# A change to a kernel

A Trainium2 kernel in raw Bass. Each change is traced through the code before it is run; then its result is given, and at the end why.

## The inputs

From the reference program:

~~~python
kernel_name = 'mk_xattn_seq_d2_seqx_r2_1d3305'
~~~

The reference program's inputs, by name, type and shape:

~~~text
x: float32 [16, 512, 512]
ctx_1024: float32 [16, 120, 512]
L0_xattn_W_q: float32 [512, 128]
L0_xattn_W_k: float32 [512, 128]
L0_xattn_W_v: float32 [512, 128]
L0_xattn_W_o: float32 [128, 512]
L0_xattn_w1: float32 [512, 512]
L0_xattn_b1: float32 [512]
L0_xattn_w2: float32 [512, 512]
L0_xattn_b2: float32 [512]
~~~

## The kernel

This version passes the check below.

~~~python
import concourse.bass as bass
from concourse import mybir
from concourse.alu_op_type import AluOpType
from contextlib import ExitStack
BATCHES, QUERIES, DIM, KEYS = 16, 512, 512, 120
HEADS, HEAD_DIM = 8, 16
PART = 128
CHUNKS = DIM // PART
TILES = QUERIES // PART
PROJ = HEADS * HEAD_DIM
HALF = HEADS // 2
SCALE = HEAD_DIM ** -0.5
PAIRS = HEADS // 2
PAIR_ROWS = 2 * HEAD_DIM
STACK = 3 * PAIR_ROWS
STACK_MAX = STACK + HEADS
HEAD_ORDER = [0, 2, 4, 6, 1, 3, 5, 7]
def cross_attention_ffn_attention(nc, xT_d, ctx_d, ctxT_d, wq_d, wk_d, wv_d, wo_d, w1T_d, b1_d, w2T_d, b2_d,
                                  ident_d, pair_rows_d, max_rows_d, outT_d):
    fp32, fp32r = mybir.dt.float32, mybir.dt.float32r
    ACT, AX = mybir.ActivationFunctionType, mybir.AxisListType
    ADD, SUB, MULT = AluOpType.add, AluOpType.subtract, AluOpType.mult
    with ExitStack() as ctx:
        def sb(name, shape, dt=fp32):
            return ctx.enter_context(nc.sbuf_tensor(name, shape, dt))
        def bank(name):
            return ctx.enter_context(nc.psum_tensor(name, [PART, 512], fp32))
        def sem(name):
            return ctx.enter_context(nc.semaphore(name))
        def split(name, shape):
            return sb(name + "_hi", shape, fp32r), sb(name + "_lo", shape, fp32r)
        wk = sb("wk", [PART, CHUNKS, PROJ])
        wv = sb("wv", [PART, CHUNKS, PROJ])
        wq = sb("wq", [PART, CHUNKS, PROJ])
        wo = sb("wo", [PROJ, DIM])
        wq_hi, wq_lo = split("wq", [PART, CHUNKS, PROJ])
        wo_hi, wo_lo = split("wo", [PROJ, DIM])
        w1T_hi, w1T_lo = split("w1T", [PART, CHUNKS, DIM])
        w2T_hi, w2T_lo = split("w2T", [PART, CHUNKS, DIM])
        b1 = sb("b1", [PART, CHUNKS])
        b2 = sb("b2", [PART, CHUNKS])
        ident = sb("ident", [PART, PART])
        pair_rows = sb("pair_rows", [STACK, 2])
        max_rows = sb("max_rows", [PART, HEADS])
        ones_cols = sb("ones_cols", [KEYS, 2, 32])
        xT = [sb(f"xT{p}", [PART, CHUNKS, QUERIES]) for p in range(2)]
        keysT = [sb(f"keysT{p}", [PART, CHUNKS, KEYS]) for p in range(2)]
        keys = [sb(f"keys{p}", [KEYS, DIM]) for p in range(2)]
        xT_hi, xT_lo = split("xT", [PART, CHUNKS, QUERIES])
        keys_hi, keys_lo = split("keys", [KEYS, DIM])
        k_parts = sb("k_parts", [STACK, PAIRS, KEYS], fp32r)
        k_stack = sb("k_stack", [PART, HEADS, KEYS], fp32r)
        v_half = sb("v_half", [KEYS, HEADS, 32])
        q_stack = sb("q_stack", [PART, PAIRS, QUERIES], fp32r)
        neg_max = sb("neg_max", [PART, TILES, STACK_MAX])
        probs = sb("probs", [KEYS, HEADS, QUERIES])
        inv_sum = sb("inv_sum", [PROJ, QUERIES])
        attnT = sb("attnT", [PROJ, QUERIES])
        attnT_hi, attnT_lo = split("attnT", [PROJ, QUERIES])
        x1T = sb("x1T", [PART, CHUNKS, QUERIES])
        x1T_hi, x1T_lo = split("x1T", [PART, CHUNKS, QUERIES])
        hT = sb("hT", [PART, 2, QUERIES])
        hT_hi, hT_lo = split("hT", [PART, CHUNKS, QUERIES])
        x2T = sb("x2T", [PART, CHUNKS, QUERIES])
        late_neg_max = sb("late_neg_max", [PART, TILES])
        late_probs = sb("late_probs", [PART, TILES, KEYS])
        late_sum = sb("late_sum", [PART, TILES])
        late_inv = sb("late_inv", [PART, TILES])
        late_norm = sb("late_norm", [PART, TILES, KEYS])
        late_probsT_hi, late_probsT_lo = split("late_probsT", [KEYS, QUERIES])
        outT = sb("outT", [PART, CHUNKS, QUERIES])
        w1T, w2T = x2T, outT
        late = [bank(f"late{i}") for i in range(2)]
        early = [bank(f"early{i}") for i in range(4)]
        numer = bank("numer")
        denom = bank("denom")
        masks_loaded = sem("masks_loaded")
        kv_weights_loaded = sem("kv_weights_loaded")
        wq_loaded = sem("wq_loaded")
        weights_loaded = sem("weights_loaded")
        x_loaded = [sem(f"x_loaded{p}") for p in range(2)]
        keysT_loaded = [sem(f"keysT_loaded{p}") for p in range(2)]
        keys_loaded = [sem(f"keys_loaded{p}") for p in range(2)]
        out_stored = sem("out_stored")
        pool_zeroed = sem("pool_zeroed")
        pool_ready = sem("pool_ready")
        dve_ready = sem("dve_ready")
        wq_split = sem("wq_split")
        wo_split = sem("wo_split")
        w1_split = sem("w1_split")
        w2_split = sem("w2_split")
        x_rounded = sem("x_rounded")
        x_split = sem("x_split")
        kv_mm = sem("kv_mm")
        k_rounded = sem("k_rounded")
        k_split = sem("k_split")
        v_copied = sem("v_copied")
        k_built = sem("k_built")
        q_mm = sem("q_mm")
        q_rounded = sem("q_rounded")
        q_split = sem("q_split")
        q_stacked = sem("q_stacked")
        rank_mm = sem("rank_mm")
        max_done = sem("max_done")
        maxT_mm = sem("maxT_mm")
        max_stacked = sem("max_stacked")
        score_mm = sem("score_mm")
        exp_done = sem("exp_done")
        pv_mm = sem("pv_mm")
        inv_done = sem("inv_done")
        attn_done = sem("attn_done")
        attn_rounded = sem("attn_rounded")
        attn_split = sem("attn_split")
        wo_mm = sem("wo_mm")
        x1_done = sem("x1_done")
        x1_rounded = sem("x1_rounded")
        x1_split = sem("x1_split")
        up_mm = sem("up_mm")
        h_rounded = sem("h_rounded")
        h_split = sem("h_split")
        down_mm = sem("down_mm")
        x2_done = sem("x2_done")
        late_score_mm = sem("late_score_mm")
        late_max_done = sem("late_max_done")
        late_exp_done = sem("late_exp_done")
        late_inv_done = sem("late_inv_done")
        late_norm_done = sem("late_norm_done")
        late_T_mm = sem("late_T_mm")
        late_T_rounded = sem("late_T_rounded")
        late_T_split = sem("late_T_split")
        keys_rounded = sem("keys_rounded")
        keys_split = sem("keys_split")
        out_mm = sem("out_mm")
        out_done = sem("out_done")
        block = ctx.enter_context(nc.Block())
        def run_steps(engine, step):
            step(-1, 1, has_late=False)
            step(0, 0, first=True)
            with engine.Fori(0, BATCHES // 2 - 2) as pair:
                step(pair, 1)
                step(pair + 1, 0)
            step(BATCHES // 2 - 2, 1)
            step(BATCHES // 2 - 1, 0, has_next=False)
            step(BATCHES // 2 - 1, 1, has_early=False)
        @block.sync
        def _(sp):
            def load(b, p):
                sp.dma_start(keysT[p][:, :, :], ctxT_d[bass.ds(b, 1)].rearrange("o p c k -> p (o c) k")).then_inc(keysT_loaded[p], 16)
                sp.dma_start(xT[p][:, :, :], xT_d[bass.ds(b, 1)].rearrange("o p c q -> p (o c) q")).then_inc(x_loaded[p], 16)
                sp.dma_start(keys[p][:, :], ctx_d[bass.ds(b, 1)].rearrange("o k d -> k (o d)")).then_inc(keys_loaded[p], 16)
            sp.dma_start(wk[:, :, :], wk_d).then_inc(kv_weights_loaded, 16)
            sp.dma_start(wv[:, :, :], wv_d).then_inc(kv_weights_loaded, 16)
            load(0, 0)
            sp.dma_start(wq[:, :, :], wq_d).then_inc(wq_loaded, 16)
            sp.dma_start(pair_rows[:, :], pair_rows_d).then_inc(masks_loaded, 16)
            sp.dma_start(max_rows[:, :], max_rows_d).then_inc(masks_loaded, 16)
            sp.dma_start(ident[:, :], ident_d).then_inc(weights_loaded, 16)
            sp.dma_start(wo[:, :], wo_d).then_inc(weights_loaded, 16)
            sp.dma_start(b1[:, :], b1_d).then_inc(weights_loaded, 16)
            sp.dma_start(b2[:, :], b2_d).then_inc(weights_loaded, 16)
            sp.dma_start(w1T[:, :, :], w1T_d).then_inc(weights_loaded, 16)
            sp.dma_start(w2T[:, :, :], w2T_d).then_inc(weights_loaded, 16)
            load(1, 1)
            def step(pair, p, loads=True):
                b = 2 * pair + p
                if loads:
                    sp.wait_ge(x1_done, CHUNKS * b + CHUNKS)
                    sp.dma_start(xT[p][:, :, :], xT_d[bass.ds(b + 2, 1)].rearrange("o p c q -> p (o c) q")).then_inc(x_loaded[p], 16)
                    sp.wait_ge(late_score_mm, b + 1)
                    sp.dma_start(keysT[p][:, :, :], ctxT_d[bass.ds(b + 2, 1)].rearrange("o p c k -> p (o c) k")).then_inc(keysT_loaded[p], 16)
                for c in range(CHUNKS):
                    sp.wait_ge(out_done, CHUNKS * b + c + 1)
                    sp.dma_start(outT_d[bass.ds(b, 1), :, c, :].rearrange("o p q -> p (o q)"), outT[:, c, :]).then_inc(out_stored, 16)
                if loads:
                    sp.dma_start(keys[p][:, :], ctx_d[bass.ds(b + 2, 1)].rearrange("o k d -> k (o d)")).then_inc(keys_loaded[p], 16)
            step(0, 0)
            with sp.Fori(0, BATCHES // 2 - 2) as pair:
                step(pair, 1)
                step(pair + 1, 0)
            step(BATCHES // 2 - 2, 1)
            step(BATCHES // 2 - 1, 0, loads=False)
            step(BATCHES // 2 - 1, 1, loads=False)
            sp.wait_ge(out_stored, 16 * CHUNKS * BATCHES)
        @block.gpsimd
        def _(pool):
            nc.gpsimd.memset(v_half[:, :, :], 0.0)
            nc.gpsimd.memset(ones_cols[:, :, :], 0.0).then_inc(pool_zeroed, 1)
            pool.wait_ge(pool_zeroed, 1)
            nc.gpsimd.memset(ones_cols[:, 0, 0:16], 1.0)
            nc.gpsimd.memset(ones_cols[:, 1, 16:32], 1.0)
            pool.wait_ge(masks_loaded, 32)
            nc.gpsimd.tensor_copy(k_stack[:, :, :], max_rows[:, :].unsqueeze(2).to_broadcast([PART, HEADS, KEYS])).then_inc(pool_ready, 1)
            pool.wait_ge(pool_ready, 1)
            def split_x(n, p):
                pool.wait_ge(x_rounded, n + 1)
                nc.gpsimd.tensor_tensor(xT_lo[:, :, :], xT[p][:, :, :], xT_hi[:, :, :].bitcast(fp32), SUB).then_inc(x_split, 1)
                pool.wait_ge(x_split, n + 1)
            def step(pair, p, has_late=True, has_early=True, first=False, has_next=True):
                b = 2 * pair + p
                a = b + 1
                if has_early:
                    pool.wait_ge(k_split, a + 1)
                    stack = k_stack[0:STACK, :, :].rearrange("r (pair odd) k -> r pair odd k", odd=2)
                    for odd in range(2):
                        rows = pair_rows[:, odd:odd + 1].unsqueeze(2).to_broadcast([STACK, PAIRS, KEYS])
                        nc.gpsimd.tensor_tensor(stack[:, :, odd, :], k_parts[:, :, :].bitcast(fp32), rows, MULT).then_inc(k_built, 1)
                        pool.wait_ge(k_built, 2 * a + odd + 1)
                if has_early and has_next:
                    split_x(a + 1, p)
                if not has_late:
                    pool.wait_ge(weights_loaded, 16 * 6)
                    pool.wait_ge(weights_loaded, 16 * 6)
                    nc.gpsimd.tensor_copy(w2T_hi[:, :, :], w2T[:, :, :]).then_inc(w2_split, 1)
                    pool.wait_ge(w2_split, 1)
                    nc.gpsimd.tensor_tensor(w2T_lo[:, :, :], w2T[:, :, :], w2T_hi[:, :, :].bitcast(fp32), SUB).then_inc(w2_split, 1)
                    pool.wait_ge(w2_split, 2)
                if has_late:
                    pool.wait_ge(keys_rounded, b + 1)
                    nc.gpsimd.tensor_tensor(keys_lo[:, :], keys[p][:, :], keys_hi[:, :].bitcast(fp32), SUB).then_inc(keys_split, 1)
                    pool.wait_ge(keys_split, b + 1)
            run_steps(pool, step)
        @block.scalar
        def _(act):
            act.wait_ge(weights_loaded, 16 * 6)
            act.wait_ge(pool_ready, 1)
            def step(pair, p, has_late=True, has_early=True, first=False, has_next=True):
                b = 2 * pair + p
                a = b + 1
                def round_k():
                    act.wait_ge(kv_mm, a + 1)
                    for pair_ in range(PAIRS):
                        last = nc.scalar.copy(k_parts[0:PAIR_ROWS, pair_, :], numer[PAIR_ROWS * pair_:PAIR_ROWS * (pair_ + 1), 0:KEYS])
                    last.then_inc(k_rounded, 1)
                def copy_v():
                    halves = early[0][0:KEYS, 0:PROJ].rearrange("k (pair odd d) -> k pair odd d", odd=2, d=HEAD_DIM)
                    pairs = v_half[:, :, :].rearrange("k (pair odd) c -> k pair odd c", odd=2)
                    nc.scalar.copy(pairs[:, :, 0, 0:HEAD_DIM], halves[:, :, 0, :])
                    nc.scalar.copy(pairs[:, :, 1, HEAD_DIM:2 * HEAD_DIM], halves[:, :, 1, :]).then_inc(v_copied, 1)
                def round_q():
                    act.wait_ge(q_mm, a + 1)
                    for pair_ in range(PAIRS):
                        nc.scalar.copy(q_stack[0:PAIR_ROWS, pair_, :], denom[PAIR_ROWS * pair_:PAIR_ROWS * (pair_ + 1), :]).then_inc(q_rounded, 1)
                def relu(c):
                    act.wait_ge(up_mm, CHUNKS * b + c + 1)
                    if c >= 2 or not first:
                        act.wait_ge(h_split, CHUNKS * b + c - 1)
                    nc.scalar.activation(hT[:, c % 2, :], late[c % 2][:, :], ACT.Relu, bias=b1[:, c:c + 1])
                    nc.scalar.activation(hT_hi[:, c, :], late[c % 2][:, :], ACT.Relu, bias=b1[:, c:c + 1]).then_inc(h_rounded, 1)
                def stack_maxima():
                    act.wait_ge(maxT_mm, a + 1)
                    for half in range(2):
                        nc.scalar.copy(q_stack[STACK:STACK_MAX, 2 * half:2 * half + 2, :],
                                       numer[STACK:STACK_MAX, :].unsqueeze(1).to_broadcast([HEADS, 2, QUERIES])).then_inc(max_stacked, 1)
                def exp(i):
                    act.wait_ge(score_mm, HEADS * a + i + 1)
                    nc.scalar.activation(probs[:, HEAD_ORDER[i], :], early[i % 4][0:KEYS, :], ACT.Exp, scale=SCALE).then_inc(exp_done, 1)
                def late_exps():
                    act.wait_ge(late_max_done, b + 1)
                    for t in range(TILES):
                        nc.scalar.activation(late_probs[:, t, :], late[0][:, t * KEYS:(t + 1) * KEYS], ACT.Exp,
                                             bias=late_neg_max[:, t:t + 1], accum_out=late_sum[:, t:t + 1]).then_inc(late_exp_done, 1)
                def round_late_probsT():
                    act.wait_ge(late_T_mm, b + 1)
                    nc.scalar.copy(late_probsT_hi[:, :], late[1][0:KEYS, :]).then_inc(late_T_rounded, 1)
                def round_attn():
                    act.wait_ge(attn_done, a + 1)
                    nc.scalar.copy(attnT_hi[:, :], attnT[:, :]).then_inc(attn_rounded, 1)
                def round_x1(c):
                    act.wait_ge(x1_done, CHUNKS * a + c + 1)
                    nc.scalar.copy(x1T_hi[:, c, :], x1T[:, c, :]).then_inc(x1_rounded, 1)
                if has_early:
                    round_q()
                    round_k()
                    copy_v()
                if has_late:
                    for c in range(CHUNKS):
                        relu(c)
                if has_early:
                    stack_maxima()
                    for i in range(HEADS):
                        exp(i)
                    round_attn()
                if has_late:
                    late_exps()
                if has_early:
                    for c in range(CHUNKS):
                        round_x1(c)
                if has_late:
                    round_late_probsT()
            run_steps(act, step)
        @block.vector
        def _(dve):
            nc.vector.memset(neg_max[:, :, :], 0.0).then_inc(dve_ready, 1)
            dve.wait_ge(dve_ready, 1)
            dve.wait_ge(wq_loaded, 16)
            nc.vector.tensor_copy(wq_hi[:, :, :], wq[:, :, :]).then_inc(wq_split, 1)
            dve.wait_ge(wq_split, 1)
            nc.vector.tensor_tensor(wq_lo[:, :, :], wq[:, :, :], wq_hi[:, :, :].bitcast(fp32), SUB).then_inc(wq_split, 1)
            dve.wait_ge(x_loaded[0], 16)
            nc.vector.tensor_copy(xT_hi[:, :, :], xT[0][:, :, :]).then_inc(x_rounded, 1)
            dve.wait_ge(x_rounded, 1)
            nc.vector.tensor_tensor(xT_lo[:, :, :], xT[0][:, :, :], xT_hi[:, :, :].bitcast(fp32), SUB).then_inc(x_split, 1)
            dve.wait_ge(weights_loaded, 16 * 6)
            nc.vector.tensor_copy(wo_hi[:, :], wo[:, :]).then_inc(wo_split, 1)
            dve.wait_ge(wo_split, 1)
            nc.vector.tensor_tensor(wo_lo[:, :], wo[:, :], wo_hi[:, :].bitcast(fp32), SUB).then_inc(wo_split, 1)
            def step(pair, p, has_late=True, has_early=True, first=False, has_next=True):
                b = 2 * pair + p
                a = b + 1
                pa = 1 - p
                def split_k():
                    dve.wait_ge(k_rounded, a + 1)
                    for pair_ in range(PAIRS):
                        nc.vector.tensor_tensor(k_parts[2 * PAIR_ROWS:STACK, pair_, :], numer[PAIR_ROWS * pair_:PAIR_ROWS * (pair_ + 1), 0:KEYS],
                                                k_parts[0:PAIR_ROWS, pair_, :].bitcast(fp32), SUB)
                    nc.vector.tensor_copy(k_parts[PAIR_ROWS:2 * PAIR_ROWS, :, :].bitcast(fp32),
                                          k_parts[0:PAIR_ROWS, :, :].bitcast(fp32)).then_inc(k_split, 1)
                def split_q():
                    for pair_ in range(PAIRS):
                        dve.wait_ge(q_rounded, PAIRS * a + pair_ + 1)
                        last = nc.vector.tensor_tensor(q_stack[PAIR_ROWS:2 * PAIR_ROWS, pair_, :], denom[PAIR_ROWS * pair_:PAIR_ROWS * (pair_ + 1), :],
                                                       q_stack[0:PAIR_ROWS, pair_, :].bitcast(fp32), SUB)
                    last.then_inc(q_split, 1)
                    nc.vector.tensor_copy(q_stack[2 * PAIR_ROWS:STACK, :, :], q_stack[0:PAIR_ROWS, :, :].bitcast(fp32)).then_inc(q_stacked, 1)
                def round_x():
                    dve.wait_ge(x_loaded[p], 16 * (pair + 2))
                    nc.vector.tensor_copy(xT_hi[:, :, :], xT[p][:, :, :]).then_inc(x_rounded, 1)
                def split_w1():
                    nc.vector.tensor_copy(w1T_hi[:, :, :], w1T[:, :, :]).then_inc(w1_split, 1)
                    dve.wait_ge(w1_split, 1)
                    nc.vector.tensor_tensor(w1T_lo[:, :, :], w1T[:, :, :], w1T_hi[:, :, :].bitcast(fp32), SUB).then_inc(w1_split, 1)
                def round_keys():
                    dve.wait_ge(keys_loaded[p], 16 * (pair + 1))
                    nc.vector.tensor_copy(keys_hi[:, :], keys[p][:, :]).then_inc(keys_rounded, 1)
                def maxima(i):
                    t, half = i // 2, i % 2
                    dve.wait_ge(rank_mm, HEADS * a + i + 1)
                    scores = early[i % 4][:, 0:HALF * KEYS].rearrange("q (h k) -> q h k", k=KEYS)
                    at = STACK + HALF * half
                    nc.vector.reduce_max(neg_max[:, t, at:at + HALF], scores, AX.X, negate=True).then_inc(max_done, 1)
                def split_h(c):
                    dve.wait_ge(h_rounded, CHUNKS * b + c + 1)
                    nc.vector.tensor_tensor(hT_lo[:, c, :], hT[:, c % 2, :], hT_hi[:, c, :].bitcast(fp32), SUB).then_inc(h_split, 1)
                def x2(c):
                    dve.wait_ge(down_mm, CHUNKS * b + c + 1)
                    nc.vector.scalar_tensor_tensor(x2T[:, c, :], late[c % 2][:, :], b2[:, c:c + 1], x1T[:, c, :], ADD, ADD).then_inc(x2_done, 1)
                def late_maxima():
                    dve.wait_ge(late_score_mm, b + 1)
                    scores = late[0][:, 0:TILES * KEYS].rearrange("q (t k) -> q t k", k=KEYS)
                    nc.vector.reduce_max(late_neg_max[:, :], scores, AX.X, negate=True).then_inc(late_max_done, 1)
                def late_normalise():
                    dve.wait_ge(late_exp_done, TILES * (b + 1))
                    nc.vector.reciprocal(late_inv[:, :], late_sum[:, :]).then_inc(late_inv_done, 1)
                    dve.wait_ge(late_inv_done, b + 1)
                    nc.vector.tensor_tensor(late_norm[:, :, :], late_probs[:, :, :],
                                            late_inv[:, :].unsqueeze(2).to_broadcast([PART, TILES, KEYS]), MULT).then_inc(late_norm_done, 1)
                def split_late_probsT():
                    dve.wait_ge(late_T_rounded, b + 1)
                    nc.vector.tensor_tensor(late_probsT_lo[:, :], late[1][0:KEYS, :], late_probsT_hi[:, :].bitcast(fp32), SUB).then_inc(late_T_split, 1)
                def normalise():
                    dve.wait_ge(pv_mm, a + 1)
                    nc.vector.reciprocal(inv_sum[:, :], denom[:, :]).then_inc(inv_done, 1)
                    dve.wait_ge(inv_done, a + 1)
                    nc.vector.tensor_tensor(attnT[:, :], numer[:, :], inv_sum[:, :], MULT).then_inc(attn_done, 1)
                def split_attn():
                    dve.wait_ge(attn_rounded, a + 1)
                    nc.vector.tensor_tensor(attnT_lo[:, :], attnT[:, :], attnT_hi[:, :].bitcast(fp32), SUB).then_inc(attn_split, 1)
                def out(c):
                    dve.wait_ge(out_mm, CHUNKS * b + c + 1)
                    if c == 0 and not first:
                        dve.wait_ge(out_stored, 16 * CHUNKS * b)
                    nc.vector.tensor_tensor(outT[:, c, :], late[c % 2][:, :], x2T[:, c, :], ADD).then_inc(out_done, 1)
                def x1(c):
                    dve.wait_ge(wo_mm, CHUNKS * a + c + 1)
                    nc.vector.tensor_tensor(x1T[:, c, :], early[c][:, :], xT[pa][:, c, :], ADD).then_inc(x1_done, 1)
                def split_x1(c):
                    dve.wait_ge(x1_rounded, CHUNKS * a + c + 1)
                    nc.vector.tensor_tensor(x1T_lo[:, c, :], x1T[:, c, :], x1T_hi[:, c, :].bitcast(fp32), SUB).then_inc(x1_split, 1)
                if has_early:
                    split_q()
                    split_k()
                if has_early and has_next:
                    round_x()
                if has_late:
                    round_keys()
                    split_h(0)
                    split_h(1)
                if has_early:
                    for i in range(4):
                        maxima(i)
                if has_late:
                    split_h(2)
                if has_early:
                    for i in range(4, HEADS):
                        maxima(i)
                if has_late:
                    split_h(3)
                    x2(0)
                    x2(1)
                    x2(2)
                else:
                    split_w1()
                if has_early:
                    normalise()
                if has_late:
                    x2(3)
                if has_early:
                    split_attn()
                if has_late:
                    late_maxima()
                if has_early:
                    x1(0)
                    x1(1)
                if has_late:
                    late_normalise()
                if has_early:
                    x1(2)
                    split_x1(0)
                    x1(3)
                if has_late:
                    split_late_probsT()
                if has_early:
                    for c in range(1, CHUNKS):
                        split_x1(c)
                if has_late:
                    for c in range(CHUNKS):
                        out(c)
            run_steps(dve, step)
        @block.tensor
        def _(pe):
            def three_passes(out, pairs, first=True, last=True):
                for n, ((w_hi, w_lo), (m_hi, m_lo)) in enumerate(pairs):
                    nc.tensor.matmul(out, w_hi, m_hi, start=first and n == 0, stop=False)
                    nc.tensor.matmul(out, w_hi, m_lo, start=False, stop=False)
                    result = nc.tensor.matmul(out, w_lo, m_hi, start=False, stop=last and n == len(pairs) - 1)
                return result
            def project_q(n, half):
                if half == 0:
                    pe.wait_ge(x_split, n + 1)
                chunks = range(2 * half, 2 * half + 2)
                result = three_passes(denom[:, :], [((wq_hi[:, c, :], wq_lo[:, c, :]), (xT_hi[:, c, :], xT_lo[:, c, :]))
                                                    for c in chunks], first=half == 0, last=half == 1)
                if half == 1:
                    result.then_inc(q_mm, 1)
            def step(pair, p, has_late=True, has_early=True, first=False, has_next=True):
                b = 2 * pair + p
                a = b + 1
                pa, turn = 1 - p, pair + p
                def project_kv():
                    pe.wait_ge(keysT_loaded[pa], 16 * (turn + 1))
                    if has_late:
                        pe.wait_ge(attn_done, a)
                        pe.wait_ge(x1_done, CHUNKS * a - 3)
                    else:
                        pe.wait_ge(kv_weights_loaded, 32)
                    for c in range(CHUNKS):
                        nc.tensor.matmul(numer[:, 0:KEYS], wk[:, c, :], keysT[pa][:, c, :], start=c == 0, stop=c == CHUNKS - 1)
                    for c in range(CHUNKS):
                        last = nc.tensor.matmul(early[0][0:KEYS, 0:PROJ], keysT[pa][:, c, :], wv[:, c, :],
                                                start=c == 0, stop=c == CHUNKS - 1)
                    last.then_inc(kv_mm, 1)
                def rank(i):
                    t, half = i // 2, i % 2
                    if i == 0:
                        pe.wait_ge(k_built, 2 * a + 2)
                        pe.wait_ge(q_stacked, a + 1)
                        pe.wait_ge(v_copied, a + 1)
                    if i < 4 and has_late:
                        pe.wait_ge(x1_done, CHUNKS * a)
                    if i >= 4:
                        pe.wait_ge(max_done, HEADS * a + i - 3)
                    for n in range(2):
                        pair_ = 2 * half + n
                        last = nc.tensor.matmul(early[i % 4][:, 2 * KEYS * n:2 * KEYS * (n + 1)], q_stack[0:STACK, pair_, t * PART:(t + 1) * PART],
                                                k_stack[0:STACK, 2 * pair_:2 * pair_ + 2, :], start=True, stop=True)
                    last.then_inc(rank_mm, 1)
                def transpose_maxima():
                    if not has_late:
                        pe.wait_ge(weights_loaded, 16 * 6)
                    pe.wait_ge(max_done, HEADS * (a + 1))
                    for t in range(TILES):
                        last = nc.tensor.transpose(numer[0:STACK_MAX, t * PART:(t + 1) * PART], neg_max[:, t, :], ident[:, :])
                    last.then_inc(maxT_mm, 1)
                def score(i):
                    h = HEAD_ORDER[i]
                    if i < 4:
                        pe.wait_ge(max_stacked, 2 * a + 1 + i // 2)
                    else:
                        pe.wait_ge(exp_done, HEADS * a + i - 3)
                    nc.tensor.matmul(early[i % 4][0:KEYS, :], k_stack[0:STACK_MAX, h, :], q_stack[0:STACK_MAX, h // 2, :],
                                     start=True, stop=True).then_inc(score_mm, 1)
                def weigh_values(odd):
                    for j in range(PAIRS):
                        pe.wait_ge(exp_done, HEADS * a + HALF * odd + j + 1)
                        h, tile = 2 * j + odd, slice(32 * j, 32 * j + 32)
                        nc.tensor.matmul(numer[tile, :], v_half[:, h, :], probs[:, h, :], start=not odd, stop=bool(odd), tile_position=(0, 32 * j))
                    for j in range(PAIRS):
                        h, tile = 2 * j + odd, slice(32 * j, 32 * j + 32)
                        last = nc.tensor.matmul(denom[tile, :], ones_cols[:, odd, :], probs[:, h, :], start=not odd, stop=bool(odd), tile_position=(0, 32 * j))
                    if odd:
                        last.then_inc(pv_mm, 1)
                def project_out(c):
                    if c == 0:
                        pe.wait_ge(attn_split, a + 1)
                        if not has_late:
                            pe.wait_ge(wo_split, 2)
                    cols = slice(c * PART, (c + 1) * PART)
                    three_passes(early[c][:, :], [((wo_hi[:, cols], wo_lo[:, cols]), (attnT_hi[:, :], attnT_lo[:, :]))]).then_inc(wo_mm, 1)
                def up(f):
                    if first and f == 0:
                        pe.wait_ge(w1_split, 2)
                    if f < 2 and not first:
                        pe.wait_ge(out_done, CHUNKS * b)
                    if f >= 2:
                        pe.wait_ge(h_rounded, CHUNKS * b + f - 1)
                    cols = slice(f * PART, (f + 1) * PART)
                    for c in range(CHUNKS):
                        if f == 0:
                            pe.wait_ge(x1_split, CHUNKS * b + c + 1)
                        result = three_passes(late[f % 2][:, :], [((w1T_hi[:, c, cols], w1T_lo[:, c, cols]), (x1T_hi[:, c, :], x1T_lo[:, c, :]))],
                                              first=c == 0, last=c == CHUNKS - 1)
                    result.then_inc(up_mm, 1)
                def down(d):
                    if first and d == 0:
                        pe.wait_ge(w2_split, 2)
                    if d == 1:
                        pe.wait_ge(h_rounded, CHUNKS * (b + 1))
                    if d >= 2:
                        pe.wait_ge(x2_done, CHUNKS * b + d - 1)
                    cols = slice(d * PART, (d + 1) * PART)
                    for c in range(CHUNKS):
                        if d == 0:
                            pe.wait_ge(h_split, CHUNKS * b + max(c, 2) + 1)
                        result = three_passes(late[d % 2][:, :], [((w2T_hi[:, c, cols], w2T_lo[:, c, cols]), (hT_hi[:, c, :], hT_lo[:, c, :]))],
                                              first=c == 0, last=c == CHUNKS - 1)
                    result.then_inc(down_mm, 1)
                def late_scores():
                    for c in range(CHUNKS):
                        pe.wait_ge(x2_done, CHUNKS * b + max(c, 2) + 1)
                        for t in range(TILES):
                            last = nc.tensor.matmul(late[0][:, t * KEYS:(t + 1) * KEYS], x2T[:, c, t * PART:(t + 1) * PART],
                                                    keysT[p][:, c, :], start=c == 0 and t == 0, stop=c == CHUNKS - 1,
                                                    skip_group_check=True)
                    last.then_inc(late_score_mm, 1)
                def late_transpose():
                    pe.wait_ge(late_norm_done, b + 1)
                    for t in range(TILES):
                        last = nc.tensor.transpose(late[1][0:KEYS, t * PART:(t + 1) * PART], late_norm[:, t, :], ident[:, :])
                    last.then_inc(late_T_mm, 1)
                def output(c):
                    if c == 0:
                        pe.wait_ge(late_T_split, b + 1)
                        pe.wait_ge(keys_split, b + 1)
                    if c >= 2:
                        pe.wait_ge(out_done, CHUNKS * b + c - 1)
                    cols = slice(c * PART, (c + 1) * PART)
                    three_passes(late[c % 2][:, :], [((keys_hi[:, cols], keys_lo[:, cols]), (late_probsT_hi[:, :], late_probsT_lo[:, :]))]).then_inc(out_mm, 1)
                if has_early:
                    project_kv()
                if has_late:
                    up(0)
                    up(1)
                if has_early:
                    for i in range(4):
                        rank(i)
                if has_late:
                    up(2)
                if has_early:
                    for i in range(4, HEADS):
                        rank(i)
                if has_late:
                    up(3)
                if has_early:
                    transpose_maxima()
                if has_late:
                    down(0)
                if has_early:
                    for i in range(4):
                        score(i)
                if has_late:
                    down(1)
                if has_early:
                    for i in range(4, HEADS):
                        score(i)
                if has_late:
                    down(2)
                if has_early:
                    weigh_values(0)
                    weigh_values(1)
                if has_late:
                    down(3)
                    late_scores()
                if has_early:
                    for c in range(CHUNKS):
                        project_out(c)
                if has_early and has_next:
                    project_q(a + 1, 0)
                if has_late:
                    late_transpose()
                if has_early and has_next:
                    project_q(a + 1, 1)
                if has_late:
                    for c in range(CHUNKS):
                        output(c)
            pe.wait_ge(wq_split, 2)
            project_q(0, 0)
            project_q(0, 1)
            run_steps(pe, step)
def kernel(x, ctx_1024, L0_xattn_W_q, L0_xattn_W_k, L0_xattn_W_v, L0_xattn_W_o,
           L0_xattn_w1, L0_xattn_b1, L0_xattn_w2, L0_xattn_b2):
    import numpy as np
    import concourse.bacc as bacc
    from concourse.bass_utils import run_bass_kernel_spmd
    def by_partition(w):
        w = np.asarray(w)
        return w.reshape(CHUNKS, PART, w.shape[1]).transpose(1, 0, 2)
    x, ctx = np.asarray(x), np.asarray(ctx_1024)
    row, head = np.arange(PART)[:, None], np.arange(HEADS)[None, :]
    inputs = {
        "xT": x.reshape(BATCHES, QUERIES, CHUNKS, PART).transpose(0, 3, 2, 1),
        "ctx": ctx,
        "ctxT": ctx.reshape(BATCHES, KEYS, CHUNKS, PART).transpose(0, 3, 2, 1),
        "wq": by_partition(L0_xattn_W_q),
        "wk": by_partition(L0_xattn_W_k),
        "wv": by_partition(L0_xattn_W_v),
        "wo": np.asarray(L0_xattn_W_o),
        "w1T": by_partition(np.asarray(L0_xattn_w1).T),
        "b1": np.asarray(L0_xattn_b1).reshape(CHUNKS, PART).T,
        "w2T": by_partition(np.asarray(L0_xattn_w2).T),
        "b2": np.asarray(L0_xattn_b2).reshape(CHUNKS, PART).T,
        "ident": np.eye(PART, dtype=np.float32),
        "pair_rows": (row[:STACK] // HEAD_DIM % 2 == head[:, :2]).astype(np.float32),
        "max_rows": (row == STACK + head).astype(np.float32),
    }
    inputs = {name + "_dram": np.ascontiguousarray(a) for name, a in inputs.items()}
    nc = bacc.Bacc("TRN2", target_bir_lowering=False, num_devices=1)
    args = [nc.dram_tensor(name, a.shape, mybir.dt.from_np(a.dtype), kind="ExternalInput").ap()
            for name, a in inputs.items()]
    outT = nc.dram_tensor("outT_dram", (BATCHES, PART, CHUNKS, QUERIES), mybir.dt.float32, kind="ExternalOutput").ap()
    cross_attention_ffn_attention(nc, *args, outT)
    result = run_bass_kernel_spmd(nc, [inputs], core_ids=[0]).results[0]["outT_dram"]
    return np.ascontiguousarray(result.transpose(0, 3, 2, 1)).reshape(BATCHES, QUERIES, DIM)
~~~

## The check

Each version is built for the chip and then run in the instruction-level simulator with its race detector on. The run must end, and the outputs must be finite and agree with the reference within bounds. A version can fail by a data race, a semaphore race, a deadlock, NaN or inf, wrong values, a read of memory that it has not written, or a refusal by the build. The simulator fills memory that was never written with NaN and refuses most reads of bytes that still belong to an earlier tile.

## Change 1, to the kernel above

~~~diff
--- before.py
+++ after.py
@@ -77,7 +77,9 @@
         masks_loaded = sem("masks_loaded")
         kv_weights_loaded = sem("kv_weights_loaded")
         wq_loaded = sem("wq_loaded")
-        weights_loaded = sem("weights_loaded")
+        small_loaded = sem("small_loaded")
+        ffn_loaded = sem("ffn_loaded")
+        first_x_loaded = [sem(f"first_x_loaded{c}") for c in range(CHUNKS)]
         x_loaded = [sem(f"x_loaded{p}") for p in range(2)]
         keysT_loaded = [sem(f"keysT_loaded{p}") for p in range(2)]
         keys_loaded = [sem(f"keys_loaded{p}") for p in range(2)]
@@ -89,6 +91,7 @@
         wo_split = sem("wo_split")
         w1_split = sem("w1_split")
         w2_split = sem("w2_split")
+        first_x_rounded = sem("first_x_rounded")
         x_rounded = sem("x_rounded")
         x_split = sem("x_split")
         kv_mm = sem("kv_mm")
@@ -144,35 +147,42 @@
             step(BATCHES // 2 - 1, 1, has_early=False)
         @block.sync
         def _(sp):
-            def load(b, p):
+            def load_x(b, p):
+                sp.dma_start(xT[p][:, :, :], xT_d[bass.ds(b, 1)].rearrange("o p c q -> p (o c) q")).then_inc(x_loaded[p], 16)
+            def load_keysT(b, p):
                 sp.dma_start(keysT[p][:, :, :], ctxT_d[bass.ds(b, 1)].rearrange("o p c k -> p (o c) k")).then_inc(keysT_loaded[p], 16)
-                sp.dma_start(xT[p][:, :, :], xT_d[bass.ds(b, 1)].rearrange("o p c q -> p (o c) q")).then_inc(x_loaded[p], 16)
+            def load_keys(b, p):
                 sp.dma_start(keys[p][:, :], ctx_d[bass.ds(b, 1)].rearrange("o k d -> k (o d)")).then_inc(keys_loaded[p], 16)
             sp.dma_start(wk[:, :, :], wk_d).then_inc(kv_weights_loaded, 16)
+            load_keysT(0, 0)
             sp.dma_start(wv[:, :, :], wv_d).then_inc(kv_weights_loaded, 16)
-            load(0, 0)
             sp.dma_start(wq[:, :, :], wq_d).then_inc(wq_loaded, 16)
+            for c in range(CHUNKS):
+                sp.dma_start(xT[0][:, c, :], xT_d[0, :, c, :]).then_inc(first_x_loaded[c], 16)
             sp.dma_start(pair_rows[:, :], pair_rows_d).then_inc(masks_loaded, 16)
             sp.dma_start(max_rows[:, :], max_rows_d).then_inc(masks_loaded, 16)
-            sp.dma_start(ident[:, :], ident_d).then_inc(weights_loaded, 16)
-            sp.dma_start(wo[:, :], wo_d).then_inc(weights_loaded, 16)
-            sp.dma_start(b1[:, :], b1_d).then_inc(weights_loaded, 16)
-            sp.dma_start(b2[:, :], b2_d).then_inc(weights_loaded, 16)
-            sp.dma_start(w1T[:, :, :], w1T_d).then_inc(weights_loaded, 16)
-            sp.dma_start(w2T[:, :, :], w2T_d).then_inc(weights_loaded, 16)
-            load(1, 1)
+            sp.dma_start(ident[:, :], ident_d).then_inc(small_loaded, 16)
+            sp.dma_start(wo[:, :], wo_d).then_inc(small_loaded, 16)
+            sp.dma_start(b1[:, :], b1_d).then_inc(small_loaded, 16)
+            sp.dma_start(b2[:, :], b2_d).then_inc(small_loaded, 16)
+            load_x(1, 1)
+            sp.dma_start(w1T[:, :, :], w1T_d).then_inc(ffn_loaded, 16)
+            load_keysT(1, 1)
+            sp.dma_start(w2T[:, :, :], w2T_d).then_inc(ffn_loaded, 16)
+            load_keys(0, 0)
+            load_keys(1, 1)
             def step(pair, p, loads=True):
                 b = 2 * pair + p
                 if loads:
                     sp.wait_ge(x1_done, CHUNKS * b + CHUNKS)
-                    sp.dma_start(xT[p][:, :, :], xT_d[bass.ds(b + 2, 1)].rearrange("o p c q -> p (o c) q")).then_inc(x_loaded[p], 16)
+                    load_x(b + 2, p)
                     sp.wait_ge(late_score_mm, b + 1)
-                    sp.dma_start(keysT[p][:, :, :], ctxT_d[bass.ds(b + 2, 1)].rearrange("o p c k -> p (o c) k")).then_inc(keysT_loaded[p], 16)
+                    load_keysT(b + 2, p)
                 for c in range(CHUNKS):
                     sp.wait_ge(out_done, CHUNKS * b + c + 1)
                     sp.dma_start(outT_d[bass.ds(b, 1), :, c, :].rearrange("o p q -> p (o q)"), outT[:, c, :]).then_inc(out_stored, 16)
                 if loads:
-                    sp.dma_start(keys[p][:, :], ctx_d[bass.ds(b + 2, 1)].rearrange("o k d -> k (o d)")).then_inc(keys_loaded[p], 16)
+                    load_keys(b + 2, p)
             step(0, 0)
             with sp.Fori(0, BATCHES // 2 - 2) as pair:
                 step(pair, 1)
@@ -192,7 +202,7 @@
             nc.gpsimd.tensor_copy(k_stack[:, :, :], max_rows[:, :].unsqueeze(2).to_broadcast([PART, HEADS, KEYS])).then_inc(pool_ready, 1)
             pool.wait_ge(pool_ready, 1)
             def split_x(n, p):
-                pool.wait_ge(x_rounded, n + 1)
+                pool.wait_ge(x_rounded, n)
                 nc.gpsimd.tensor_tensor(xT_lo[:, :, :], xT[p][:, :, :], xT_hi[:, :, :].bitcast(fp32), SUB).then_inc(x_split, 1)
                 pool.wait_ge(x_split, n + 1)
             def step(pair, p, has_late=True, has_early=True, first=False, has_next=True):
@@ -208,8 +218,7 @@
                 if has_early and has_next:
                     split_x(a + 1, p)
                 if not has_late:
-                    pool.wait_ge(weights_loaded, 16 * 6)
-                    pool.wait_ge(weights_loaded, 16 * 6)
+                    pool.wait_ge(ffn_loaded, 32)
                     nc.gpsimd.tensor_copy(w2T_hi[:, :, :], w2T[:, :, :]).then_inc(w2_split, 1)
                     pool.wait_ge(w2_split, 1)
                     nc.gpsimd.tensor_tensor(w2T_lo[:, :, :], w2T[:, :, :], w2T_hi[:, :, :].bitcast(fp32), SUB).then_inc(w2_split, 1)
@@ -218,11 +227,15 @@
                     pool.wait_ge(keys_rounded, b + 1)
                     nc.gpsimd.tensor_tensor(keys_lo[:, :], keys[p][:, :], keys_hi[:, :].bitcast(fp32), SUB).then_inc(keys_split, 1)
                     pool.wait_ge(keys_split, b + 1)
+                if has_early:
+                    for c in range(CHUNKS):
+                        pool.wait_ge(x1_rounded, CHUNKS * a + c + 1)
+                        nc.gpsimd.tensor_tensor(x1T_lo[:, c, :], x1T[:, c, :], x1T_hi[:, c, :].bitcast(fp32), SUB).then_inc(x1_split, 1)
+                    pool.wait_ge(x1_split, CHUNKS * (a + 1))
             run_steps(pool, step)
         @block.scalar
         def _(act):
-            act.wait_ge(weights_loaded, 16 * 6)
-            act.wait_ge(pool_ready, 1)
+            act.wait_ge(pool_zeroed, 1)
             def step(pair, p, has_late=True, has_early=True, first=False, has_next=True):
                 b = 2 * pair + p
                 a = b + 1
@@ -242,6 +255,8 @@
                         nc.scalar.copy(q_stack[0:PAIR_ROWS, pair_, :], denom[PAIR_ROWS * pair_:PAIR_ROWS * (pair_ + 1), :]).then_inc(q_rounded, 1)
                 def relu(c):
                     act.wait_ge(up_mm, CHUNKS * b + c + 1)
+                    if first and c == 0:
+                        act.wait_ge(small_loaded, 16 * 4)
                     if c >= 2 or not first:
                         act.wait_ge(h_split, CHUNKS * b + c - 1)
                     nc.scalar.activation(hT[:, c % 2, :], late[c % 2][:, :], ACT.Relu, bias=b1[:, c:c + 1])
@@ -268,10 +283,13 @@
                 def round_x1(c):
                     act.wait_ge(x1_done, CHUNKS * a + c + 1)
                     nc.scalar.copy(x1T_hi[:, c, :], x1T[:, c, :]).then_inc(x1_rounded, 1)
-                if has_early:
+                if has_early and has_late:
                     round_q()
+                if has_early:
                     round_k()
                     copy_v()
+                if not has_late:
+                    round_q()
                 if has_late:
                     for c in range(CHUNKS):
                         relu(c)
@@ -283,10 +301,13 @@
                 if has_late:
                     late_exps()
                 if has_early:
-                    for c in range(CHUNKS):
-                        round_x1(c)
+                    round_x1(0)
+                    round_x1(1)
+                    round_x1(2)
                 if has_late:
                     round_late_probsT()
+                if has_early:
+                    round_x1(3)
             run_steps(act, step)
         @block.vector
         def _(dve):
@@ -296,14 +317,17 @@
             nc.vector.tensor_copy(wq_hi[:, :, :], wq[:, :, :]).then_inc(wq_split, 1)
             dve.wait_ge(wq_split, 1)
             nc.vector.tensor_tensor(wq_lo[:, :, :], wq[:, :, :], wq_hi[:, :, :].bitcast(fp32), SUB).then_inc(wq_split, 1)
-            dve.wait_ge(x_loaded[0], 16)
-            nc.vector.tensor_copy(xT_hi[:, :, :], xT[0][:, :, :]).then_inc(x_rounded, 1)
-            dve.wait_ge(x_rounded, 1)
-            nc.vector.tensor_tensor(xT_lo[:, :, :], xT[0][:, :, :], xT_hi[:, :, :].bitcast(fp32), SUB).then_inc(x_split, 1)
-            dve.wait_ge(weights_loaded, 16 * 6)
-            nc.vector.tensor_copy(wo_hi[:, :], wo[:, :]).then_inc(wo_split, 1)
-            dve.wait_ge(wo_split, 1)
-            nc.vector.tensor_tensor(wo_lo[:, :], wo[:, :], wo_hi[:, :].bitcast(fp32), SUB).then_inc(wo_split, 1)
+            for c in range(CHUNKS):
+                dve.wait_ge(first_x_loaded[c], 16)
+                nc.vector.tensor_copy(xT_hi[:, c, :], xT[0][:, c, :]).then_inc(first_x_rounded, 1)
+                dve.wait_ge(first_x_rounded, c + 1)
+                last = nc.vector.tensor_tensor(xT_lo[:, c, :], xT[0][:, c, :], xT_hi[:, c, :].bitcast(fp32), SUB)
+            last.then_inc(x_split, 1)
+            def split_wo():
+                dve.wait_ge(small_loaded, 16 * 4)
+                nc.vector.tensor_copy(wo_hi[:, :], wo[:, :]).then_inc(wo_split, 1)
+                dve.wait_ge(wo_split, 1)
+                nc.vector.tensor_tensor(wo_lo[:, :], wo[:, :], wo_hi[:, :].bitcast(fp32), SUB).then_inc(wo_split, 1)
             def step(pair, p, has_late=True, has_early=True, first=False, has_next=True):
                 b = 2 * pair + p
                 a = b + 1
@@ -321,11 +345,13 @@
                         last = nc.vector.tensor_tensor(q_stack[PAIR_ROWS:2 * PAIR_ROWS, pair_, :], denom[PAIR_ROWS * pair_:PAIR_ROWS * (pair_ + 1), :],
                                                        q_stack[0:PAIR_ROWS, pair_, :].bitcast(fp32), SUB)
                     last.then_inc(q_split, 1)
+                def stack_q():
                     nc.vector.tensor_copy(q_stack[2 * PAIR_ROWS:STACK, :, :], q_stack[0:PAIR_ROWS, :, :].bitcast(fp32)).then_inc(q_stacked, 1)
                 def round_x():
-                    dve.wait_ge(x_loaded[p], 16 * (pair + 2))
+                    dve.wait_ge(x_loaded[p], 16 * (pair + 1 + p))
                     nc.vector.tensor_copy(xT_hi[:, :, :], xT[p][:, :, :]).then_inc(x_rounded, 1)
                 def split_w1():
+                    dve.wait_ge(ffn_loaded, 32)
                     nc.vector.tensor_copy(w1T_hi[:, :, :], w1T[:, :, :]).then_inc(w1_split, 1)
                     dve.wait_ge(w1_split, 1)
                     nc.vector.tensor_tensor(w1T_lo[:, :, :], w1T[:, :, :], w1T_hi[:, :, :].bitcast(fp32), SUB).then_inc(w1_split, 1)
@@ -373,32 +399,34 @@
                 def x1(c):
                     dve.wait_ge(wo_mm, CHUNKS * a + c + 1)
                     nc.vector.tensor_tensor(x1T[:, c, :], early[c][:, :], xT[pa][:, c, :], ADD).then_inc(x1_done, 1)
-                def split_x1(c):
-                    dve.wait_ge(x1_rounded, CHUNKS * a + c + 1)
-                    nc.vector.tensor_tensor(x1T_lo[:, c, :], x1T[:, c, :], x1T_hi[:, c, :].bitcast(fp32), SUB).then_inc(x1_split, 1)
-                if has_early:
+                if has_early and has_late:
                     split_q()
+                if has_early:
                     split_k()
+                if not has_late:
+                    split_q()
+                if has_early:
+                    stack_q()
+                    for i in range(4):
+                        maxima(i)
+                if has_late:
+                    split_h(0)
+                    split_h(1)
+                if has_early:
+                    for i in range(4, HEADS):
+                        maxima(i)
+                if has_late:
+                    split_h(2)
+                    split_h(3)
+                    x2(0)
                 if has_early and has_next:
                     round_x()
                 if has_late:
                     round_keys()
-                    split_h(0)
-                    split_h(1)
-                if has_early:
-                    for i in range(4):
-                        maxima(i)
-                if has_late:
-                    split_h(2)
-                if has_early:
-                    for i in range(4, HEADS):
-                        maxima(i)
-                if has_late:
-                    split_h(3)
-                    x2(0)
                     x2(1)
                     x2(2)
                 else:
+                    split_wo()
                     split_w1()
                 if has_early:
                     normalise()
@@ -415,14 +443,9 @@
                     late_normalise()
                 if has_early:
                     x1(2)
-                    split_x1(0)
                     x1(3)
                 if has_late:
                     split_late_probsT()
-                if has_early:
-                    for c in range(1, CHUNKS):
-                        split_x1(c)
-                if has_late:
                     for c in range(CHUNKS):
                         out(c)
             run_steps(dve, step)
@@ -434,13 +457,12 @@
                     nc.tensor.matmul(out, w_hi, m_lo, start=False, stop=False)
                     result = nc.tensor.matmul(out, w_lo, m_hi, start=False, stop=last and n == len(pairs) - 1)
                 return result
-            def project_q(n, half):
-                if half == 0:
+            def project_q(n, chunks):
+                if 0 in chunks:
                     pe.wait_ge(x_split, n + 1)
-                chunks = range(2 * half, 2 * half + 2)
                 result = three_passes(denom[:, :], [((wq_hi[:, c, :], wq_lo[:, c, :]), (xT_hi[:, c, :], xT_lo[:, c, :]))
-                                                    for c in chunks], first=half == 0, last=half == 1)
-                if half == 1:
+                                                    for c in chunks], first=0 in chunks, last=CHUNKS - 1 in chunks)
+                if CHUNKS - 1 in chunks:
                     result.then_inc(q_mm, 1)
             def step(pair, p, has_late=True, has_early=True, first=False, has_next=True):
                 b = 2 * pair + p
@@ -476,7 +498,7 @@
                     last.then_inc(rank_mm, 1)
                 def transpose_maxima():
                     if not has_late:
-                        pe.wait_ge(weights_loaded, 16 * 6)
+                        pe.wait_ge(small_loaded, 16 * 4)
                     pe.wait_ge(max_done, HEADS * (a + 1))
                     for t in range(TILES):
                         last = nc.tensor.transpose(numer[0:STACK_MAX, t * PART:(t + 1) * PART], neg_max[:, t, :], ident[:, :])
@@ -557,6 +579,9 @@
                     three_passes(late[c % 2][:, :], [((keys_hi[:, cols], keys_lo[:, cols]), (late_probsT_hi[:, :], late_probsT_lo[:, :]))]).then_inc(out_mm, 1)
                 if has_early:
                     project_kv()
+                if not has_late:
+                    pe.wait_ge(wq_split, 2)
+                    project_q(0, range(CHUNKS))
                 if has_late:
                     up(0)
                     up(1)
@@ -594,17 +619,14 @@
                     for c in range(CHUNKS):
                         project_out(c)
                 if has_early and has_next:
-                    project_q(a + 1, 0)
+                    project_q(a + 1, range(1))
                 if has_late:
                     late_transpose()
                 if has_early and has_next:
-                    project_q(a + 1, 1)
+                    project_q(a + 1, range(1, CHUNKS))
                 if has_late:
                     for c in range(CHUNKS):
                         output(c)
-            pe.wait_ge(wq_split, 2)
-            project_q(0, 0)
-            project_q(0, 1)
             run_steps(pe, step)
 def kernel(x, ctx_1024, L0_xattn_W_q, L0_xattn_W_k, L0_xattn_W_v, L0_xattn_W_o,
            L0_xattn_w1, L0_xattn_b1, L0_xattn_w2, L0_xattn_b2):
~~~

### Trace

1. Inventory, in diff order.
- Semaphores: `weights_loaded` becomes `small_loaded` (4 DMAs) and `ffn_loaded` (2 DMAs). `first_x_loaded[0..3]` and `first_x_rounded` are new.
- SP: `load` is cut into three helpers. Batch 0's `xT[0]` arrives as four chunk DMAs, and the order of loads changes.
- Pool: `split_x` waits `x_rounded >= n`. The w2 split waits `ffn_loaded`. The x1T_lo loop moves here.
- ACT: the opening wait is only `pool_zeroed`. relu(0) waits `small_loaded` in the first late step. `round_q` follows `copy_v` at step -1, and `round_x1(3)` follows `round_late_probsT`.
- DVE: chunked split of batch 0, `split_wo` inside step -1, `stack_q` separate, a new `round_x` count, the early maxima before split_h, `round_x`/`round_keys` after x2(0), and no `split_x1`.
- PE: `project_q` takes chunks (1 + 3), `project_q(0)` moves after `project_kv` of step -1, and `transpose_maxima` waits `small_loaded`.

2. `x_loaded` counts. Parity 1: batch 1 brings 16, batch 3 brings 32. `16 * (pair + 1 + p)` gives 16 at step(-1,1) and 32 at step(0,1). Parity 0: batch 0 no longer counts, so batch 2 brings 16 and batch 4 brings 32. The wait gives 16 at step(0,0) and 32 at step(1,0). The last, step(6,1), loads batch 15 (b = 13, b+2 = 15). It is the eighth load of parity 1, and the wait is 16*8. All agree.

3. `x_rounded` counts. Batch 0 now increments `first_x_rounded`, so round_x for batch n makes x_rounded equal n. Pool calls split_x(a+1): n = 1 at step -1 waits 1, and n = 15 waits 15. `x_split` gets 1 from DVE's prelude, then Pool's increments. Pool's first follows `x_rounded >= 1`, which DVE issues long after the prelude, so the increments keep their order.

4. Batch 0 chunks. Could PE read xT_lo chunks 0..2 whose writes carry no increment? Only chunk 3's subtraction has `last.then_inc(x_split, 1)`. The Trainium skill states that VectorE's queue is strict FIFO, and chunks 1..3 each stand behind a `first_x_rounded` wait. Each chunk's hi copy is waited for by `first_x_rounded, c + 1` before its subtraction reads it, which also covers the page's warning on same-engine reads.

5. Does late `round_x` overwrite xT_hi in use? DVE passes split_q(a) first. That waits q_rounded, thus q_mm a+1, thus every matmul of project_q(a). Pool's read of xT_hi for batch a precedes that through x_split. At step -1, project_q(0) is likewise finished before split_q. No overlap.

6. Start of PE and ACT. PE: project_kv (keysT_loaded[0] 16, kv_weights 32), then kv_mm 1, then wq_split 2 and x_split 1, then q_mm 1. ACT: round_k on kv_mm, copy_v, then round_q on q_mm. DVE: split_k on k_rounded, then split_q on q_rounded. None waits backward. ACT's copy_v reads early[0], DVE's split_k reads numer, and PE writes denom: three different banks.

7. ACT drops `pool_ready`. copy_v writes v_half, whose zeroing has no increment. The increment is on the following Pool memset of ones_cols. Each Q7 core works through instructions in turn on its own partitions, and completion needs all eight cores. So pool_zeroed = 1 implies v_half is zeroed. The max_rows copy into k_stack and the 1.0 memsets are read only by PE, behind `pe.wait_ge(k_built, 2 * a + 2)`, which Pool raises after its own `pool_ready` wait.

8. First readers of the small tensors. b1: relu(0) of step 0 waits 64. b2: x2 runs after split_wo's wait of 64 on DVE. ident: transpose_maxima waits 64. wo: split_wo; PE waits wo_split 2 at project_out(0). w1T: split_w1 waits ffn 32, and x2T, its alias, is first written by DVE's x2 after w1_split 2. w2T: Pool waits 32; outT is first written after down, which waited w2_split 2. Every count is the full sum of its DMAs.

9. x1T_lo on Pool. Reads of x1T and x1T_hi stand behind `x1_rounded, CHUNKS * a + c + 1`, which itself follows x1_done. Does the new x1T_lo overwrite what up() still reads? x1_rounded(a,c) follows wo_mm(a), and PE issued that after all up() of batch b. Does DVE overwrite x1T before Pool has read it? x1(a+1,c) waits wo_mm for a+1. PE reaches that only after up(0) of batch a waited x1_split up to 4a+4. ACT's reads of x1T are before the same increments. x2 reads finish before x1(0): late_maxima, ahead of it on DVE, waits late_score_mm b+1, and PE's late_scores waited x2_done up to 4b+4. Closed in both directions. x1_split now has a single incrementing engine, and Pool ends with a wait for 4(a+1).

10. xT reload. load_x(b+2,p) waits x1_done 4b+4. Readers are round_x(b), Pool's split_x(b) and x1(b). Pool's read leads to x_split, q_mm, then x1_done. For b = 0 both readers are on DVE. keysT and keys conditions are unchanged. round_keys moved later, but keys_hi's earlier readers ended before the preceding out(3). The keys reload waits for all out_done of b, and those follow keys_split.

11. Cycle hunt in a middle step. PE: kv, up0, up1, rank0-3. rank(0) needs k_built and q_stacked, both given at the start. DVE maxima 0-3 need only those ranks. ACT relu(0), relu(1) need earlier h_split values. up(2) needs h_rounded 4b+1: relu(0). DVE then does split_h(0), (1); relu(2) needs 4b+1. Ranks 4-7 need the maxima, already issued or next in DVE order; rank(7) waits max_done +4. up(3) needs relu(1). split_h(2), split_h(3) then need relu(2), relu(3). down(0) starts after h_split 4b+3, which also shows late[0] was read. x2(0) follows.

12. Next, round_x waits for a load gated by x1_done of the previous step and by SP's completed preceding step, whose out_done values DVE has already given. So it ends. x2(1) gives down(3) its value. Pool's split_x then keys_lo follow DVE's order round_x, round_keys. project_q(a+1, range(1)) waits x_split, which Pool gives before its x1 loop. late_transpose follows, then round_late_probsT, then round_x1(3), then Pool's last x1_split, which only Pool's own closing wait and the next up(0) need. DVE's x1(3) does not wait on it. Step 0 has the same shape, with h_split skipped for c < 2. Step(7,0) drops round_x, split_x and project_q together; step(7,1) drops all early parts together. No cycle.

13. Accumulation in denom. `first=0 in chunks` holds for range(1), `last` for range(1, 4). Between them only late[1] is written. denom's old sums were read by normalise before attn_split, which project_out(0) awaited. The step -1 call covers all four chunks with one start and one stop.

14. stack_q after split_k: q_stacked follows split_q in DVE's queue, so PE's wait covers all q_stack rows 0:96. Rows of the previous batch were read by its scores before q_mm. ACT and DVE meet in denom only on different quadrants, each guarded by q_rounded.

15. Weighing. Counts, buffer reuse and queue order all close, and operands keep engines and memories they may use (Pool touches SBUF only). The riskiest new access is Pool's read of x1T and write of x1T_lo, closed by `pe.wait_ge(x1_split, CHUNKS * b + c + 1)` together with the x1_rounded wait. The v_half ordering through pool_zeroed comes second. The forecast is a pass.

Verdict before the run: it passes the check (chance of passing: 90 in 100).

### Result

The version passed the check.

## Why change 1 passed

A near version deadlocked:

~~~text
DeadlockException: Deadlock detected!
simulate(): machine quiescent with 43 timeline(s) still parked — deadlock:
  core 0 I-1559: parked on SemWait { wait: SyncWait { sync_type: semaphore, id: 125, ant_name: Some("x_split"), wait_mode: sem_ge_imm, wait_value: Some(1), wait_reg: None }, receive_overhead_ns: 29 }
  core 0 I-243: parked on SemWait { wait: SyncWait { sync_type: semaphore, id: 128, ant_name: Some("k_split"), wait_mode: sem_ge_imm, wait_value: Some(1), wait_reg: None }, receive_overhead_ns: 35 }
  core 0 I-436: parked on SemWait { wait: SyncWait { sync_type: semaphore, id: 131, ant_name: Some("q_mm"), wait_mode: sem_ge_imm, wait_value: Som
~~~

From that version to this one:

~~~diff
--- before.py
+++ after.py
@@ -318,5 +318,4 @@
             dve.wait_ge(wq_split, 1)
             nc.vector.tensor_tensor(wq_lo[:, :, :], wq[:, :, :], wq_hi[:, :, :].bitcast(fp32), SUB).then_inc(wq_split, 1)
-            dve.wait_ge(x_loaded[0], 16)
             for c in range(CHUNKS):
                 dve.wait_ge(first_x_loaded[c], 16)
~~~

The place most exposed is batch 0's x load. It now signals only `first_x_loaded[c]`, so `x_loaded[0]` gets its first 16 from `load_x(b + 2, p)` in SP's `step(0, 0)`. That load stands behind `sp.wait_ge(x1_done, CHUNKS * b + CHUNKS)`, a wait for 4, and `x1_done` comes from DVE's own step -1.

The near version kept `dve.wait_ge(x_loaded[0], 16)` before the chunk loop, closing the cycle: DVE's prelude needs SP's load, and SP needs DVE's x1. The message fits. PE is parked on `x_split` 1, which only the end of that prelude raises, and the wait for `q_mm` 1 is likely ACT's `round_q`. Pool is parked on `k_split` 1, raised by DVE's `split_k`. DVE's own wait is not in the printed part.

This version waits only `dve.wait_ge(first_x_loaded[c], 16)`, fed by one unconditional DMA per chunk. The first `x_loaded[0]` wait is `16 * (pair + 1 + p)` = 16 at `step(0, 0)`, after step -1 has raised `x1_done` to 4. The deciding rule comes from the code: a wait must not depend on an increment that itself depends on passing that wait.

The trace in hindsight. Step 2 decided it: batch 0 no longer counts on parity 0, and the waits 16 for batch 2 and 32 for batch 4 match the loads. Steps 6 and 12 add that no start-up or middle wait points backward. One gap is that the `first_x_loaded[c]` waits of 16 were never counted against their single DMA each. The run settles, for the simulator, the v_half doubt of step 7 and the cycle hunts of steps 11 and 12. It settles nothing about the chip, where step 7 rests on completion needing all eight Q7 cores, as the GPSIMD reference states.

To carry over. When a first load is moved to a new semaphore, list every remaining wait on the old one and find which DMA now gives its first increment, and whether that DMA is itself gated by the waiting engine's later work.
